# Weight look-up moved from bitwise selects on the Vector engine to a Scalar/Vector pipeline: leaves by activation, one unit of lookahead, new semaphores, three index buffers and a new look schedule

A Trainium2 kernel in raw Bass, reviewed for correctness before it was run.

## The reference

~~~python
import numpy as np
import jax
import jax.numpy as jnp
def _softmax(x, axis=-1):
    return jax.nn.softmax(x, axis=axis)
def _gelu(x):
    return jax.nn.gelu(x, approximate=True)
def _silu(x):
    return jax.nn.silu(x)
def _sigmoid(x):
    return jax.nn.sigmoid(x)
def _layernorm(x, axis=-1, eps=1e-05):
    m = jnp.mean(x, axis=axis, keepdims=True)
    v = jnp.var(x, axis=axis, keepdims=True)
    return (x - m) / jnp.sqrt(v + eps)
def _scatter_add(tgt, idx, src, axis=0):
    return tgt.at[idx].add(src)
def _segment_sum(src, seg, n):
    return jax.ops.segment_sum(src, seg, n)
kernel_name = 'mk_seq_preln_d1_jaxref_r4_56402a'
def setup_inputs(seed: int=0):
    np.random.seed(seed)
    _w = jnp.asarray
    def _L0_attn_setup():
        import jax, jax.numpy as jnp
        import numpy as np
        EMBED_DIM = 512
        NUM_HEADS = 32
        HEAD_DIM = EMBED_DIM // NUM_HEADS
        BATCH = 2
        SEQ_LEN = 512
        key = jax.random.key(seed)
        ks = jax.random.split(key, 5)
        scale = 1.0 / np.sqrt(EMBED_DIM)
        x = jax.random.normal(ks[0], (BATCH, SEQ_LEN, EMBED_DIM), dtype=jnp.float32)
        Wq = jax.random.normal(ks[1], (EMBED_DIM, EMBED_DIM), dtype=jnp.float32) * scale
        Wk = jax.random.normal(ks[2], (EMBED_DIM, EMBED_DIM), dtype=jnp.float32) * scale
        Wv = jax.random.normal(ks[3], (EMBED_DIM, EMBED_DIM), dtype=jnp.float32) * scale
        Wo = jax.random.normal(ks[4], (EMBED_DIM, EMBED_DIM), dtype=jnp.float32) * scale
        return {'x': x, 'Wq': Wq, 'Wk': Wk, 'Wv': Wv, 'Wo': Wo}
    _L0_attn_in = _L0_attn_setup()
    def _L0_ffn_setup():
        import jax, jax.numpy as jnp
        import numpy as np
        HIDDEN = 512
        INTER = 1376
        LUT_SIZE = 16
        def _ghost_linear(x, idx, lut):
            w = lut[idx]
            return jnp.einsum('bsh,oh->bso', x, w)
        key = jax.random.key(seed)
        k_x, k_lut, k_g, k_u, k_d = jax.random.split(key, 5)
        x = jax.random.normal(k_x, (2, 1024, HIDDEN), dtype=jnp.float32)
        lut = jax.random.normal(k_lut, (LUT_SIZE,), dtype=jnp.float32) * 0.02
        gate_idx = jax.random.randint(k_g, (INTER, HIDDEN), 0, LUT_SIZE, dtype=jnp.int32)
        up_idx = jax.random.randint(k_u, (INTER, HIDDEN), 0, LUT_SIZE, dtype=jnp.int32)
        down_idx = jax.random.randint(k_d, (HIDDEN, INTER), 0, LUT_SIZE, dtype=jnp.int32)
        return {'x': x, 'lut': lut, 'gate_idx': gate_idx, 'up_idx': up_idx, 'down_idx': down_idx}
    _L0_ffn_in = _L0_ffn_setup()
    _d = {'L0_attn_x': _L0_attn_in['x'], 'L0_attn_Wq': _L0_attn_in['Wq'], 'L0_attn_Wk': _L0_attn_in['Wk'], 'L0_attn_Wv': _L0_attn_in['Wv'], 'L0_attn_Wo': _L0_attn_in['Wo'], 'L0_ffn_lut': _L0_ffn_in['lut'], 'L0_ffn_gate_idx': _L0_ffn_in['gate_idx'], 'L0_ffn_up_idx': _L0_ffn_in['up_idx'], 'L0_ffn_down_idx': _L0_ffn_in['down_idx']}
    _x0 = _d['L0_attn_x']
    _d['L0_attn_x'] = jax.random.normal(jax.random.fold_in(jax.random.key(seed), 1), (2, 2048, 512), dtype=_x0.dtype)
    del _x0
    return _d
def reference(L0_attn_x, L0_attn_Wq, L0_attn_Wk, L0_attn_Wv, L0_attn_Wo, L0_ffn_lut, L0_ffn_gate_idx, L0_ffn_up_idx, L0_ffn_down_idx):
    def _L0_attn_ref(x, Wq, Wk, Wv, Wo):
        import jax, jax.numpy as jnp
        import numpy as np
        EMBED_DIM = 512
        NUM_HEADS = 32
        HEAD_DIM = EMBED_DIM // NUM_HEADS
        BATCH = 2
        SEQ_LEN = 512
        q = jnp.einsum('bse,ef->bsf', x, Wq)
        k = jnp.einsum('bse,ef->bsf', x, Wk)
        v = jnp.einsum('bse,ef->bsf', x, Wv)
        qT = jnp.swapaxes(q, 1, 2)
        kT = jnp.swapaxes(k, 1, 2)
        vT = jnp.swapaxes(v, 1, 2)
        attn_scores = jnp.einsum('bes,bfs->bef', qT, kT) / np.sqrt(HEAD_DIM)
        attn_weights = jax.nn.softmax(attn_scores, axis=-1)
        attn_output = jnp.einsum('bef,bfs->bes', attn_weights, vT)
        attn_output = jnp.swapaxes(attn_output, 1, 2)
        return jnp.einsum('bse,ef->bsf', attn_output, Wo)
    def _L0_ffn_ref(x, lut, gate_idx, up_idx, down_idx):
        import jax, jax.numpy as jnp
        import numpy as np
        HIDDEN = 512
        INTER = 1376
        LUT_SIZE = 16
        def _ghost_linear(x, idx, lut):
            w = lut[idx]
            return jnp.einsum('bsh,oh->bso', x, w)
        gate = _ghost_linear(x, gate_idx, lut)
        up = _ghost_linear(x, up_idx, lut)
        h = jax.nn.silu(gate) * up
        return _ghost_linear(h, down_idx, lut)
    x = L0_attn_x
    x = x + _L0_attn_ref(_layernorm(x, axis=-1), L0_attn_Wq, L0_attn_Wk, L0_attn_Wv, L0_attn_Wo)
    x = x + _L0_ffn_ref(_layernorm(x, axis=-1), L0_ffn_lut, L0_ffn_gate_idx, L0_ffn_up_idx, L0_ffn_down_idx)
    return x
_drawn_inputs = setup_inputs
def setup_inputs(seed=0):
    import zlib
    import numpy as np
    out = dict(_drawn_inputs(seed))
    spreads = {}
    factors = {}
    for name, (base, spread) in spreads.items():
        noise = np.random.default_rng([zlib.crc32(name.encode()), seed]).standard_normal(out[name].shape)
        drawn = base * np.exp(spread * noise) if base else spread * noise
        out[name] = jnp.asarray(drawn.astype(out[name].dtype))
    for name, factor in factors.items():
        out[name] = (out[name] * factor).astype(out[name].dtype)
    return out
~~~

## The kernel before

This version passed the check below.

Parts that the change does not touch are left out, as marked.

~~~python
from contextlib import ExitStack
import concourse.bass as bass
from concourse import mybir
from concourse.alu_op_type import AluOpType as ALU
ACT = mybir.ActivationFunctionType
AX_X = mybir.AxisListType.X
F32 = mybir.dt.float32
F32R = mybir.dt.float32r
BF16 = mybir.dt.bfloat16
I32 = mybir.dt.int32
U8 = mybir.dt.uint8
P = 128
EPS = 1e-5
RSQRT_SEED = float(0x5F3759DF)
NEWTON = 3
KIB = 1024
def preln_attention_ghost_ffn(nc, x_in, wq_in, wk_in, wv_in, wo_in, lut_in, gate_in, up_in, down_in, out):
    B, S, D = x_in.shape
    I = gate_in.shape[0]
    LUT = lut_in.shape[0]
    K = D // P
    T = 4
    BT = T * P
    NG = B * S // BT
    GB = S // BT
    C = -(-I // P)
    HALF = LUT // 2
    SCALE = 1.0 / float((D // 32) ** 0.5)
    def rows(c):
        return min(P, I - c * P)
    U = 3 * C
    U_EARLY = 21
    LOOKS_GRAM, LOOKS_CHAIN = 2, 6
    assert (D, K, C, NG, GB, LUT) == (512, 4, 11, 8, 4, 16)
    xb_dram = x_in.rearrange("b s d -> (b s) d").rearrange("(n p t) d -> n p t d", p=P, t=T)
    ob_dram = out.rearrange("b s d -> (b s) d").rearrange("(n p t) d -> n p t d", p=P, t=T)
    ctx = ExitStack()
    with ctx:
        base = 16512
        def at(name, kib, shape, dt):
            return nc.alloc_sbuf_tensor_at(name, shape, dt, offset=base + int(kib * KIB))
        def sem(name):
            return ctx.enter_context(nc.semaphore(name))
        w_hi = [at(f"w_hi{c}", 12 * c, [P, 3, D], F32R) for c in range(C)]
        w_lo = [at(f"w_lo{c}", 12 * c + 6, [P, 3, D], F32R) for c in range(C)]
        x2t_hi = at("x2t_hi", 132, [P, K, BT], F32R)
# ... lines 47 to 60 left out
        wa = (at("wa_hi", 132, [P, K, D], F32R), at("wa_lo", 140, [P, K, D], F32R))
        wb = (at("wb_hi", 164, [P, K, D], F32R), at("wb_lo", 124, [P, K, D], F32R))
        raw = [at(f"raw{i}", 184 + 2 * i, [P, D], F32) for i in range(2)]
        full = [at(f"full{i}", 178 + 2 * i, [P, D], F32) for i in range(2)]
        xg = [at(f"xg{i}", kib, [P, T, D], F32) for i, kib in enumerate((76, 84, 156))]
        xg_hi = [at(f"xg_hi{i}", 108 + 4 * i, [P, D], F32R) for i in range(4)]
        xg_lo = [at(f"xg_lo{i}", 110 + 4 * i, [P, D], F32R) for i in range(4)]
        xg_n = [at(f"xg_n{i}", 148 + 2 * i, [P, D], F32) for i in range(4)]
        idx_raw = [at(f"idx_raw{i}", 92 + 2 * i, [P, D], I32) for i in range(8)]
        idx_bf = [at(f"idx_bf{i}", 172 + 1 * i, [P, D], BF16) for i in range(4)]
        idx_out = [at(f"idx_out{i}", 182 + i / 2, [P, D], U8) for i in range(4)]
        picked = [at("picked0", 188, [P, D], F32), at("picked1", 190, [P, D], F32)]
        part = [at(f"part{i}", kib, [P, D], F32) for i, kib in enumerate((192, 194, 196, 205.75))]
        high_mask = at("high_mask", 198, [P, D], I32)
        bit_mask = [at(f"bit_mask{i}", 200 + i / 2, [P, D], U8) for i in range(3)]
        idx_in = [at(f"idx_in{i}", 201.5 + i / 2, [P, D], U8) for i in range(4)]
        ident = at("ident", 204, [P, P], F32)
        ident_bf = at("ident_bf", 204.5, [P, P], BF16)
        lut = at("lut", 204.75, [P, LUT], F32)
        lut_x = at("lut_x", 204.8125, [P, HALF], I32)
        bn = at("bn", 204.875, [P, T, 6], F32)
        mv = at("mv", 205, [P, T, 2], F32)
        var = at("var", 205.0625, [P, T], F32)
        tmp = at("tmp", 205.125, [P, T], F32)
        rstd = [at(f"rstd{i}", 205.1875 + i / 16, [P, T], F32) for i in range(2)]
        shift = [at(f"shift{i}", 205.3125 + i / 16, [P, T], F32) for i in range(2)]
        smax = at("smax", 205.4375, [P, 2 * K], F32)
        sbias = at("sbias", 205.5, [P, 2 * K], F32)
        ssum = at("ssum", 205.5625, [P, 2 * K], F32)
        srec = at("srec", 205.625, [P, 2 * K], F32)
        bank = [ctx.enter_context(nc.psum_tensor(f"bank{i}", [P, D], F32)) for i in range(8)]
        idx_dram = nc.dram_tensor("idx_scratch", (U, P, D), U8).ap()
        m_dram = nc.dram_tensor("m_scratch", (B, 2, P, K * D), F32).ap()
        const_made = sem("const_made")
        lut_loaded = sem("lut_loaded")
        dve_steps = sem("dve_steps")
        idx_loaded = [sem(f"idx_loaded{i}") for i in range(8)]
        idx_cast = sem("idx_cast")
        idx_turned = sem("idx_turned")
        idx_laid = sem("idx_laid")
        idx_stored = [sem(f"idx_stored{i}") for i in range(4)]
        idx_back = [sem(f"idx_back{i}") for i in range(4)]
        idx_cleared = sem("idx_cleared")
        mirrored = sem("mirrored")
        mirror_taken = sem("mirror_taken")
        picked_done = sem("picked_done")
        w_hi_done = sem("w_hi_done")
        w_lo_done = sem("w_lo_done")
        xg_loaded = [sem(f"xg_loaded{i}") for i in range(3)]
        xg_stats = sem("xg_stats")
        xg_normed = sem("xg_normed")
        xg_hi_done = sem("xg_hi_done")
        xg_lo_done = sem("xg_lo_done")
        xg_used = sem("xg_used")
# ... lines 115 to 150 left out
        GRAM, PROD, SCORE, TURN_V, MIX, FOLD = "gram", "prod", "score", "turn_v", "mix", "fold"
        groups = [(GRAM, 0), (GRAM, 1), (PROD, 0), (PROD, 1), (SCORE, 0), (SCORE, 1),
                  (TURN_V, 0), (MIX, 0), (MIX, 1), (FOLD, 0), (FOLD, 1)]
        number = {g: q for q, g in enumerate(groups)}
        LAST_ITEM = K * len(groups)
        WK, WQ, WO, WV = range(4)
        raws = [wk_in, wq_in, wo_in, wv_in]
        split_into = {WK: wa, WQ: wb, WO: wa}
        def product_bank(n):
            return bank[4 * (n // K % 2) + n % K]
        def result_of(n):
            (name, b), m = groups[n // K], n % K
            if name == TURN_V:
                return [a[:, :, m * P:(m + 1) * P] for a in wb]
            pair = {GRAM: mat_x[b], SCORE: mat_x[b], PROD: mat_y[b], MIX: mat_y[b],
                    FOLD: (m_hi, m_lo) if b == 0 else wa}[name]
            first = gram_first(m) if name == GRAM else 0
            return [a[:, m, first:] for a in pair]
        def as_result(n, tile):
            name, m = groups[n // K][0], n % K
            if name == TURN_V:
                return tile[:].rearrange("p (k d) -> p k d", k=K)
            return tile[:, gram_first(m):] if name == GRAM else tile[:]
        def gram_first(m):
            return P * min(m, K - 2)
        def is_score(n):
            return groups[n // K][0] == SCORE
        OPS = 19
        timeline = []
        looked = [0]
        def look(n, limit):
            for _ in range(min(n, OPS * limit - looked[0])):
                timeline.append(("look", looked[0]))
                looked[0] += 1
                if looked[0] % OPS == 0:
                    timeline.append(("built", looked[0] // OPS - 1))
        def room(n):
            return 15 if n < K * (number[(MIX, 0)] + 1) else 18 if n < K * (number[(FOLD, 0)] + 1) else 21
        idx_per_tile = [1 + (i % 4 == 3) if i < T * GB else (i >= T * GB + 4) + (i == T * NG - 1) for i in range(T * NG)]
        assert sum(idx_per_tile) == U
        MIRROR_AT = T * NG - 4
        U_HIGH_BANKS = sum(idx_per_tile[0:T * GB])
        U_BEFORE_MIRROR = sum(idx_per_tile[0:MIRROR_AT])
        AHEAD = 2
        timeline += [("cast", u) for u in range(3)] + [("stats", 0)] + [("gram_in", i) for i in range(AHEAD)]
        u = 0
        for i in range(T * NG):
            if i % T == 0 and i // T + 1 < NG:
                timeline.append(("stats", i // T + 1))
            if i + AHEAD < T * NG:
                timeline.append(("gram_in", i + AHEAD))
            for _ in range(idx_per_tile[i]):
                timeline += ([("cast", u + 3)] if u + 3 < U else []) + [("idx", u)]
                u += 1
            timeline.append(("gram", i))
            if T * GB <= i < T * GB + K:
                timeline.append(("take", i - T * GB))
            if 12 <= i < 28 and i % 2 == 0:
                timeline.append(("raw", divmod((i - 12) // 2, K)))
            if i == MIRROR_AT - 1:
                timeline.append(("mirror", 0))
            look(LOOKS_GRAM if i >= 8 else 0, 15)
        for n in range(K, LAST_ITEM):
            if n == K * number[(PROD, 1)]:
                timeline.append(("mirror", 1))
            if n >= 2 * K:
                timeline.append(("product", n))
            timeline.append(("take", n))
            if is_score(n):
                if is_score(n - 1):
                    timeline.append(("norm", n - 1))
                if not is_score(n + 1):
                    timeline.append(("norm", n))
                if n < K * (number[(SCORE, 0)] + 1):
                    timeline.append(("raw", (WO, n % K)))
            look(LOOKS_CHAIN, room(n))
        timeline.append(("first", "ln1"))
        for t in range(T):
            look(8, U_EARLY)
            timeline.append(("first", t))
        look(8, U_EARLY)
        timeline.append(("first", "ln2"))
        look(8, U_EARLY)
        timeline.append(("first", "x2"))
        look(OPS * U_EARLY, U_EARLY)
        def late_units(c):
            return [u for u in range(U_EARLY, U) if (u - U_EARLY) * 9 // (U - U_EARLY) == c]
        def idx_bank(u):
            return bank[(4 if u < U_HIGH_BANKS else 0) + u % 4][:].bitcast(BF16)
        class Block:
            def __init__(self, j, off):
                self.j, self.off = j, off
                fixed = isinstance(j, int)
                self.n = 2 * j + off
                self.first = fixed and self.n == 0
                self.last = fixed and self.n == NG - 1
                self.parity = off % 2
                self.half = j + off // 2
            def next(self):
                return None if self.last else Block(self.j, self.off + 1)
            def count(self, per, i):
                return per * self.n + (i + 1)
        LN1_STATS, LN1, TURN, LN2 = 1, 2, 3, 8
        def preparation(b, c):
            if b.last:
                return []
            if b.first:
                every = ["stats1", "ln1", ("turn", 0)]
                for t in range(T):
                    every += [("attend", t)] + ([("turn", t + 1)] if t + 1 < T else [])
                return every + ["stats2", "ln2"] if c == C - 1 else []
            steps = {LN1_STATS: ["stats1"], LN1: ["ln1"], LN2: ["ln2"], TURN + T: [("attend", T - 1), "stats2"]}
            for t in range(T):
                if TURN + t <= c and c == TURN + t:
                    return ([("attend", t - 1)] if t else []) + [("turn", t)]
            return steps.get(c, [])
        def every_block(eng, run):
            with eng.Fori(0, (NG - 2) // 2) as j:
# ... lines 269 to 273 left out
        def _(sp):
# ... lines 275 to 286 left out
            def store_idx(u):
                sp.wait_ge(idx_laid, u + 1)
                sp.dma_start(idx_dram[u], idx_out[u % 4][:]).then_inc(idx_stored[u % 4], 16)
            def load_raw(w, k):
                r = K * w + k
                if r >= K * WV + 2:
                    sp.wait_ge(product_done, K * number[(TURN_V, 0)] + r - K * WV - 1)
                elif r >= 2:
                    sp.wait_ge(raw_lo_done, r - 1)
# ... lines 296 to 322 left out
            load_raw(WV, 3)
            def flat(tile):
                return tile[:].rearrange("p k d -> p (k d)").bitcast(F32)
            for b, pair in enumerate(((m_hi, m_lo), wa)):
# ... lines 327 to 361 left out
        def _(pool):
            pool.dma_start(lut[:], lut_in.rearrange("(a n) -> a n", a=1).to_broadcast([P, LUT])).then_inc(lut_loaded, 16)
            pool.memset(ident[:], 0.0).then_inc(const_made, 1)
            pool.memset(ident_bf[:], 0.0).then_inc(const_made, 1)
            for tile in idx_out:
                pool.memset(tile[:], 0).then_inc(idx_cleared, 1)
            pool.wait_ge(const_made, 2)
            for one in (ident, ident_bf):
                pool.affine_select(out=one[:], in_=one[:], compare_op=ALU.not_equal, fill=1.0, base=0,
                                   pattern=[[-1, P]], channel_multiplier=1).then_inc(const_made, 1)
            def low(out_, whole, high):
                return pool.tensor_tensor(out_, whole, high.bitcast(F32), ALU.subtract)
            def weight_low(u):
                c, kind = u // 3, u % 3
                pool.wait_ge(w_hi_done, u + 1)
                low(w_lo[c][:, kind, :], picked[u % 2][:], w_hi[c][:, kind, :]).then_inc(w_lo_done, 1)
            for stage, arg in timeline:
                if stage == "gram_in":
# ... lines 380 to 382 left out
                if stage == "raw":
# ... lines 384 to 387 left out
                    low(lo[:, k, :], raw[r % 2][:], hi[:, k, :]).then_inc(raw_lo_done, 1)
                if (stage == "take" and not is_score(arg)) or stage == "norm":
                    hi, lo = result_of(arg)
                    pool.wait_ge(product_hi, arg + 1)
# ... lines 392 to 397 left out
                    n = rows(c)
                    pool.wait_ge(h_hi_done, b.count(C, c))
                    low(h_lo[c % 2][0:n, :], h_full[0:n, :], h_hi[c % 2][0:n, :]).then_inc(h_lo_done, 1)
                    if b.first:
                        for u in late_units(c):
                            weight_low(u)
            ffn(Block(0, 0))
            every_block(pool, ffn)
        @blk.scalar
        def _(act):
            def fetch_idx(u):
                act.wait_ge(idx_stored[u % 4], 16 * (u // 4 + 1))
                act.dma_start(idx_in[u % 4][:], idx_dram[u]).then_inc(idx_back[u % 4], 16)
            def weight_high(u):
                c, kind = u // 3, u % 3
                act.wait_ge(picked_done, u + 1)
                if u + 4 < U:
                    fetch_idx(u + 4)
                if u == 15:
                    act.wait_ge(product_done, K * (number[(MIX, 0)] + 1))
                if u == 18:
                    act.wait_ge(product_done, K * (number[(FOLD, 0)] + 1))
                if u == 21:
                    act.wait_ge(product_done, LAST_ITEM)
                act.copy(w_hi[c][:, kind, :], picked[u % 2][:]).then_inc(w_hi_done, 1)
            def turn_first(step):
                if step == "ln1":
                    act.wait_ge(product_lo, LAST_ITEM)
                    normalise(Block(0, 0), xn_first, 0)
                elif step == "ln2":
                    normalise(Block(0, 0), xn_first, 1)
                elif step == "x2":
                    x2_high(Block(0, 0))
                else:
                    x_high(Block(0, 0), step)
            def normalise(b, into, second):
                stats, done = ((ln1_stats, ln1_done), (ln2_stats, ln2_done))[second]
                act.wait_ge(stats, b.count(1, 0))
                for t in range(T):
                    act.activation(into[:, t, :], x1[b.parity][:, t, :], ACT.Identity, bias=shift[second][:, t:t + 1],
                                   scale=rstd[second][:, t:t + 1]).then_inc(done, 1)
            def x_high(b, t):
                act.wait_ge(xt_turned, b.count(T, t))
                if not (b.first and t == 0):
                    act.wait_ge(attn_done, b.count(T, t - 1))
                else:
# ... lines 444 to 451 left out
            for stage, arg in timeline:
                if stage == "idx":
                    u, c, kind = arg, arg // 3, arg % 3
                    n = rows(c)
                    act.wait_ge(idx_turned, u + 1)
                    if u == 0:
                        act.wait_ge(idx_cleared, 4)
                    if u >= 4:
                        act.wait_ge(idx_stored[u % 4], 16 * (u // 4))
                    src = idx_bank(u)[:, 0:D].rearrange("p (k i) -> p k i", k=K)
                    dst = idx_out[u % 4][:].rearrange("p (k i) -> p k i", k=K)
                    if kind < 2:
                        src, dst = src[:, :, 0:n], dst[:, :, 0:n]
                    else:
                        src, dst = src[0:n], dst[0:n]
                    act.copy(dst, src).then_inc(idx_laid, 1)
                    if 4 <= u < 8:
                        fetch_idx(u - 4)
                if stage == "gram_in":
                    i = arg
                    g, t = i // T, i % T
                    act.wait_ge(xg_stats, g + 1)
                    if i >= 4:
                        act.wait_ge(xg_lo_done, i - 3)
                    act.activation(xg_n[i % 4][:], xg[g % 3][:, t, :], ACT.Identity, bias=shift[g % 2][:, t:t + 1],
                                   scale=rstd[g % 2][:, t:t + 1]).then_inc(xg_normed, 1)
                    act.wait_ge(xg_normed, i + 1)
                    if i >= 4:
                        act.wait_ge(xg_used, i - 3)
# ... lines 481 to 488 left out
                if stage == "take":
# ... lines 490 to 494 left out
                    if is_score(n):
# ... lines 496 to 498 left out
                        act.wait_ge(sbias_done, s + 1)
                        act.activation(full[n % 2][:], product_bank(n)[:], ACT.Exp, bias=sbias[:, s:s + 1], scale=SCALE,
                                       accum_out=ssum[:, s:s + 1]).then_inc(product_taken, 1)
                    else:
# ... lines 503 to 506 left out
                if stage == "norm":
                    n, s = arg, arg - K * number[(SCORE, 0)]
                    act.wait_ge(srec_done, s + 1)
                    act.activation(full[n % 2][:], full[n % 2][:], ACT.Copy, scale=srec[:, s:s + 1]).then_inc(snorm_done, 1)
                    act.wait_ge(snorm_done, s + 1)
                    act.copy(result_of(n)[0], full[n % 2][:]).then_inc(product_hi, 1)
                if stage == "mirror":
                    hi, lo = mat_x[arg]
                    turned = bank[4 * arg:4 * arg + 3]
                    act.wait_ge(mirrored, arg + 1)
                    for whole, half in zip(turned, (hi, lo)):
                        act.copy(half[:, 2:K, 0:2 * P], whole[:].rearrange("p (k d) -> p k d", k=2))
                    act.copy(hi[:, 1, 0:P], turned[2][:, 0:P])
                    act.copy(lo[:, 1, 0:P], turned[2][:, P:2 * P]).then_inc(mirror_taken, 1)
                if stage == "built":
                    weight_high(arg)
                if stage == "first":
                    turn_first(arg)
            def ffn(b):
                for c in range(C):
                    n = rows(c)
                    act.wait_ge(gate_done, b.count(C, c))
                    if not (b.first and c == 0):
                        act.wait_ge(h_done, b.count(C, c - 1))
                    act.activation(h_gate[0:n, :], bank[4][0:n, :], ACT.Silu).then_inc(silu_done, 1)
                    act.wait_ge(h_done, b.count(C, c))
                    if b.first and c == 0:
                        act.wait_ge(x2_turned, K)
                    if c >= 2:
                        act.wait_ge(down_done, b.count(C, c - 2))
                    elif not b.first:
                        act.wait_ge(down_done, b.count(C, -1))
                    act.copy(h_hi[c % 2][0:n, :], h_full[0:n, :]).then_inc(h_hi_done, 1)
                    if b.first:
                        for u in late_units(c):
                            weight_high(u)
                    for step in preparation(b, c):
                        if step == "ln1":
                            act.wait_ge(x2_turned, b.count(K, K - 1))
                            normalise(b.next(), xn, 0)
                        elif step == "ln2":
                            act.wait_ge(xt_turned, b.next().count(T, T - 1))
                            normalise(b.next(), xn, 1)
                        elif step[0] == "turn":
                            x_high(b.next(), step[1])
                if not b.last:
                    x2_high(b.next())
            ffn(Block(0, 0))
            every_block(act, ffn)
        @blk.tensor
        def _(pe):
            def products(out_, terms):
                last = None
                for i, ((lh, ll), (rh, rl)) in enumerate(terms):
                    for j, (a, b) in enumerate(((lh, rh), (ll, rh), (lh, rl))):
                        last = pe.matmul(out_, a, b, start=(i == 0 and j == 0), stop=(i == len(terms) - 1 and j == 2))
                return last
            def turn_x(b, source, t):
                pe.wait_ge(ln1_done, b.count(T, t))
                if b.first and t == 0:
                    pe.wait_ge(product_taken, LAST_ITEM)
                elif t == 0:
# ... lines 569 to 574 left out
            def attend(b, t):
                pe.wait_ge(xt_lo_done, b.count(T, t))
                if b.first and t == 0:
                    pe.wait_ge(product_lo, K * (number[(FOLD, 0)] + 1))
                if t:
                    pe.wait_ge(x1_done, b.count(T, t - 1))
                if not (isinstance(b.n, int) and b.n < 2):
                    pe.wait_ge(m_loaded, 32 * b.half)
                products(bank[7][:], [((xt_hi[:, k, :], xt_lo[:, k, :]), (m_hi[:, k, :], m_lo[:, k, :]))
# ... lines 584 to 596 left out
            for stage, arg in timeline:
                if stage == "idx":
                    u, c, kind = arg, arg // 3, arg % 3
                    n = rows(c)
# ... lines 601 to 678 left out
            def ffn(b):
                def down(c):
                    n = rows(c)
                    pe.wait_ge(h_lo_done, b.count(C, c))
                    if c == 0 and not b.first:
                        pe.wait_ge(y_added, b.count(T, -1))
                    if b.first:
                        pe.wait_ge(w_lo_done, 3 * c + 3)
                    for t in range(T):
                        tokens = slice(t * P, (t + 1) * P)
                        hi, lo = h_hi[c % 2][0:n, tokens], h_lo[c % 2][0:n, tokens]
                        w = w_hi[c][0:n, 2, :], w_lo[c][0:n, 2, :]
                        for j, (a, x) in enumerate(((hi, w[0]), (lo, w[0]), (hi, w[1]))):
                            last = pe.matmul(bank[t][:], a, x, start=(c == 0 and j == 0), stop=(c == C - 1 and j == 2))
                    last.then_inc(down_done, 1)
                for c in range(C):
# ... lines 695 to 697 left out
                    for kind, done, read in ((0, gate_done, silu_done), (1, up_done, h_done)):
                        if b.first:
                            pe.wait_ge(w_lo_done, 3 * c + kind + 1)
                        if not (b.first and c == 0):
                            pe.wait_ge(read, b.count(C, c - 1))
                        products(bank[4 + kind][0:n, :],
                                 [([w[c][:, kind, k * P:k * P + n] for w in (w_hi, w_lo)], (x2t_hi[:, k, :], x2t_lo[:, k, :]))
                                  for k in range(K)]).then_inc(done, 1)
                    for step in preparation(b, c):
                        if step[0] == "turn":
                            turn_x(b.next(), xn, step[1])
                        elif step[0] == "attend":
                            attend(b.next(), step[1])
                    if c == C - 1 and not b.last:
                        turn_x2(b.next(), xn, 0)
                        turn_x2(b.next(), xn, 1)
                    if c:
                        down(c - 1)
                if not b.last:
                    turn_x2(b.next(), xn, 2)
                    turn_x2(b.next(), xn, 3)
# ... lines 719 to 722 left out
        def _(dve):
            class Steps:
                base, n = 0, 0
            def step(ins):
                Steps.n += 1
                ins.then_inc(dve_steps, 1)
                return Steps.base + Steps.n
            def need(value):
                dve.wait_ge(dve_steps, value)
            def norm_stats(x, which, done):
                for t in range(T):
                    last = dve.bn_stats(bn[:, t, :], x[:, t, :])
                need(step(last))
                dve.memset(tmp[:], 0.0)
                for t in range(T):
                    last = dve.bn_aggr(mv[:, t, :], bn[:, t, :])
                need(step(last))
                need(step(dve.tensor_scalar(var[:], mv[:, :, 1], EPS, None, ALU.add)))
                y = rstd[which]
                need(step(dve.tensor_scalar(y[:].bitcast(I32), var[:].bitcast(I32), -0.5, RSQRT_SEED, ALU.mult, ALU.add)))
                for _ in range(NEWTON):
                    need(step(dve.tensor_tensor(tmp[:], y[:], y[:], ALU.mult)))
                    need(step(dve.scalar_tensor_tensor(out=tmp[:], in0=tmp[:], scalar=-0.5, in1=var[:], op0=ALU.mult, op1=ALU.mult)))
                    need(step(dve.scalar_tensor_tensor(out=y[:], in0=tmp[:], scalar=1.5, in1=y[:], op0=ALU.add, op1=ALU.mult)))
                dve.scalar_tensor_tensor(out=shift[which][:], in0=mv[:, :, 0], scalar=-1.0, in1=y[:], op0=ALU.mult,
                                         op1=ALU.mult).then_inc(done, 1)
            STEPS_PER_NORM = 4 + 3 * NEWTON
            def leaf(tile, j, used=None):
                if used is not None:
                    need(used)
                return step(dve.tensor_scalar(tile[:].bitcast(I32), high_mask[:], lut_x[:, j:j + 1], lut[:, j:j + 1].bitcast(I32),
                                              ALU.bitwise_and, ALU.bitwise_xor))
            def merge(bit, keep, other, ready):
                need(ready)
                return step(dve.copy_predicated(keep[:], bit_mask[bit][:], other[:]))
            def look_up(u):
                r, (x, y, z, w) = picked[u % 2], part
                idx = idx_in[u % 4]
                dve.wait_ge(idx_back[u % 4], 16 * (u // 4 + 1))
                if u >= 1:
                    dve.wait_ge(picked_done, u)
                if u >= 2:
                    dve.wait_ge(w_lo_done, u - 1)
                mask = step(dve.tensor_scalar(high_mask[:], idx[:], float(HALF), -1.0, ALU.is_ge, ALU.mult))
                yield
                for bit in range(3):
                    step(dve.tensor_scalar(bit_mask[bit][:], idx[:], 1 << bit, None, ALU.bitwise_and))
                    yield
                need(mask)
                leaf(r, 0)
                yield
                x1_ = leaf(x, 1)
                yield
                leaf(y, 2)
                yield
                z3 = leaf(z, 3)
                yield
                rx = merge(0, r, x, x1_)
                yield
                yz = merge(0, y, z, z3)
                yield
                leaf(x, 4, rx)
                yield
                ry = merge(1, r, y, yz)
                yield
                w5 = leaf(w, 5)
                yield
                leaf(z, 6)
                yield
                xw = merge(0, x, w, w5)
                yield
                y7 = leaf(y, 7, ry)
                yield
                zy = merge(0, z, y, y7)
                yield
                xz = merge(1, x, z, zy)
                yield
                need(xz)
                dve.copy_predicated(r[:], bit_mask[2][:], x[:]).then_inc(picked_done, 1)
                yield
            def x_low(b, t):
                dve.wait_ge(xt_hi_done, b.count(T, t))
                dve.tensor_tensor(xt_lo[:].rearrange("p k s -> p (k s)"), bank[6][:],
                                  xt_hi[:].rearrange("p k s -> p (k s)").bitcast(F32), ALU.subtract).then_inc(xt_lo_done, 1)
            def add_attention(b, t):
                dve.wait_ge(attn_done, b.count(T, t))
                dve.wait_ge(ln1_done, b.count(T, t))
                dve.tensor_tensor(x1[b.parity][:, t, :], bank[7][:], x1[b.parity][:, t, :], ALU.add).then_inc(x1_done, 1)
            def x2_low(b):
                for k in range(K):
                    dve.wait_ge(x2_hi_done, b.count(K, k))
                    dve.tensor_tensor(x2t_lo[:, k, :], bank[6 + k % 2][:], x2t_hi[:, k, :].bitcast(F32),
                                      ALU.subtract).then_inc(x2_lo_done, 1)
            def stats1(b):
                dve.wait_ge(x_loaded[b.parity], 16 * (b.half + 1))
                if not b.first:
                    dve.wait_ge(ln1_done, b.count(T, -1))
                norm_stats(x1[b.parity], 0, ln1_stats)
            def stats2(b):
                dve.wait_ge(x1_done, b.count(T, T - 1))
                if not b.first:
                    dve.wait_ge(ln2_done, b.count(T, -1))
                norm_stats(x1[b.parity], 1, ln2_stats)
            first = Block(0, 0)
            looks = (None for u in range(U) for _ in look_up(u))
            dve.wait_ge(lut_loaded, 16)
            need(step(dve.tensor_tensor(lut_x[:], lut[:, 0:HALF].bitcast(I32), lut[:, HALF:LUT].bitcast(I32), ALU.bitwise_xor)))
            for stage, arg in timeline:
                if stage == "cast":
                    u, c, kind = arg, arg // 3, arg % 3
                    n = rows(c)
                    dve.wait_ge(idx_loaded[u % 8], 16 * (u // 8 + 1))
                    if u >= 4:
                        dve.wait_ge(idx_turned, u - 3)
                    src, dst = idx_raw[u % 8][:, :], idx_bf[u % 4][:, :]
                    if kind < 2:
                        src, dst = src[0:n, :], dst[0:n, :]
                    else:
                        src, dst = (a.rearrange("p (k i) -> p k i", k=K)[:, :, 0:n] for a in (src, dst))
                    dve.tensor_copy(dst, src).then_inc(idx_cast, 1)
                if stage == "stats":
# ... lines 844 to 847 left out
                    norm_stats(xg[g % 3], g % 2, xg_stats)
                if stage == "take" and is_score(arg):
                    s = arg - K * number[(SCORE, 0)]
                    dve.wait_ge(product_done, arg + 1)
                    dve.reduce_max(smax[:, s:s + 1], product_bank(arg)[:], AX_X).then_inc(smax_done, 1)
                if stage == "norm":
                    s = arg - K * number[(SCORE, 0)]
                    dve.wait_ge(product_taken, arg + 1)
                    dve.reciprocal(srec[:, s:s + 1], ssum[:, s:s + 1]).then_inc(srec_done, 1)
                if stage == "look":
                    next(looks)
                if stage == "first":
                    if arg == "ln1":
# ... lines 861 to 869 left out
            def ffn(b):
                for c in range(C):
                    n = rows(c)
                    dve.wait_ge(up_done, b.count(C, c))
                    dve.wait_ge(silu_done, b.count(C, c))
                    if not (b.first and c == 0):
                        dve.wait_ge(h_lo_done, b.count(C, c - 1))
                    dve.tensor_tensor(h_full[0:n, :], bank[5][0:n, :], h_gate[0:n, :], ALU.mult).then_inc(h_done, 1)
                    if b.first:
                        for u in late_units(c):
                            for _ in range(OPS):
                                next(looks)
                    for s in preparation(b, c):
                        if s == "stats1":
# ... lines 884 to 888 left out
                        elif s[0] == "attend":
                            add_attention(b.next(), s[1])
                if not b.last:
                    x2_low(b.next())
                dve.wait_ge(down_done, b.count(C, C - 1))
                for t in range(T):
                    dve.tensor_tensor(x1[b.parity][:, t, :], bank[t][:], x1[b.parity][:, t, :], ALU.add).then_inc(y_added, 1)
            ffn(first)
            begun, pairs = Steps.n, (NG - 2) // 2
# ... lines 898 to 904 left out
_INS = ["L0_attn_x", "L0_attn_Wq", "L0_attn_Wk", "L0_attn_Wv", "L0_attn_Wo", "L0_ffn_lut", "L0_ffn_gate_idx",
        "L0_ffn_up_idx", "L0_ffn_down_idx"]
_ARGS = ["x_in", "wq_in", "wk_in", "wv_in", "wo_in", "lut_in", "gate_in", "up_in", "down_in"]
def kernel(**inputs):
# ... lines 909 to 914 left out
    for name, arg in zip(_INS, _ARGS):
        a = _np.ascontiguousarray(inputs[name])
        arrays[f"in_{name}"] = a
        args[arg] = nc.dram_tensor(f"in_{name}", a.shape, _mybir.dt.from_np(a.dtype), kind="ExternalInput").ap()
    shape = arrays["in_L0_attn_x"].shape
    out = nc.dram_tensor("out_dram", shape, _mybir.dt.float32, kind="ExternalOutput").ap()
# ... lines 921 to 924 left out
~~~

## The change

The change takes load off the Vector engine while the 16-entry table look-up builds the FFN weights. A leaf is now `lut[j] + high_bit * (lut[j+8] - lut[j])`. Scalar makes seven of the eight leaves with `ACT.Identity` and per-partition scale and bias. Vector keeps leaf 0, the bit masks and the predicated merges, and prepares unit u+1 while it finishes unit u. A unit drops from 19 Vector operations to 12, so more look-ups fit into the gram and chain phases. The hand-over runs through `high_made`, `leaf_made`, `merged` and `step_made`.

~~~diff
--- before.py
+++ after.py
@@ -30,8 +30,9 @@
         return min(P, I - c * P)
     U = 3 * C
     U_EARLY = 21
     LOOKS_GRAM, LOOKS_CHAIN = 2, 6
+    LOOKS_FIRST = 16, 20, 12, 8
     assert (D, K, C, NG, GB, LUT) == (512, 4, 11, 8, 4, 16)
     xb_dram = x_in.rearrange("b s d -> (b s) d").rearrange("(n p t) d -> n p t d", p=P, t=T)
     ob_dram = out.rearrange("b s d -> (b s) d").rearrange("(n p t) d -> n p t d", p=P, t=T)
     ctx = ExitStack()
@@ -69,16 +70,16 @@
         idx_raw = [at(f"idx_raw{i}", 92 + 2 * i, [P, D], I32) for i in range(8)]
         idx_bf = [at(f"idx_bf{i}", 172 + 1 * i, [P, D], BF16) for i in range(4)]
         idx_out = [at(f"idx_out{i}", 182 + i / 2, [P, D], U8) for i in range(4)]
         picked = [at("picked0", 188, [P, D], F32), at("picked1", 190, [P, D], F32)]
-        part = [at(f"part{i}", kib, [P, D], F32) for i, kib in enumerate((192, 194, 196, 205.75))]
-        high_mask = at("high_mask", 198, [P, D], I32)
+        part = [at(f"part{i}", kib, [P, D], F32) for i, kib in enumerate((192, 194, 196, 198, 205.75))]
+        high_bit = [at(f"high_bit{i}", 203 + i / 2, [P, D], U8) for i in range(2)]
         bit_mask = [at(f"bit_mask{i}", 200 + i / 2, [P, D], U8) for i in range(3)]
-        idx_in = [at(f"idx_in{i}", 201.5 + i / 2, [P, D], U8) for i in range(4)]
+        idx_in = [at(f"idx_in{i}", 201.5 + i / 2, [P, D], U8) for i in range(3)]
         ident = at("ident", 204, [P, P], F32)
         ident_bf = at("ident_bf", 204.5, [P, P], BF16)
         lut = at("lut", 204.75, [P, LUT], F32)
-        lut_x = at("lut_x", 204.8125, [P, HALF], I32)
+        lut_step = at("lut_step", 204.8125, [P, HALF], F32)
         bn = at("bn", 204.875, [P, T, 6], F32)
         mv = at("mv", 205, [P, T, 2], F32)
         var = at("var", 205.0625, [P, T], F32)
         tmp = at("tmp", 205.125, [P, T], F32)
@@ -98,9 +99,13 @@
         idx_cast = sem("idx_cast")
         idx_turned = sem("idx_turned")
         idx_laid = sem("idx_laid")
         idx_stored = [sem(f"idx_stored{i}") for i in range(4)]
-        idx_back = [sem(f"idx_back{i}") for i in range(4)]
+        idx_back = [sem(f"idx_back{i}") for i in range(3)]
+        step_made = sem("step_made")
+        high_made = sem("high_made")
+        leaf_made = sem("leaf_made")
+        merged = sem("merged")
         idx_cleared = sem("idx_cleared")
         mirrored = sem("mirrored")
         mirror_taken = sem("mirror_taken")
         picked_done = sem("picked_done")
@@ -174,9 +179,19 @@
         def gram_first(m):
             return P * min(m, K - 2)
         def is_score(n):
             return groups[n // K][0] == SCORE
-        OPS = 19
+        OPS = 12
+        LEAVES = [2, 3, 1, 5, 4, 7, 6]
+        LEAVES_NEXT = {5: [2, 3], 6: [1, 5], 9: [4]}
+        LEAVES_SAME = {0: [7], 1: [6]}
+        tile_of_leaf = {1: 0, 2: 1, 3: 2, 4: 3, 5: 4, 6: 0, 7: 2}
+        YZ, RX, WV, RY, XZ, WX = range(6)
+        MERGES = 6
+        def merge_count(u, which):
+            return MERGES * u + which + 1
+        def leaf_count(u, j):
+            return len(LEAVES) * u + LEAVES.index(j) + 1
         timeline = []
         looked = [0]
         def look(n, limit):
             for _ in range(min(n, OPS * limit - looked[0])):
@@ -223,15 +238,16 @@
                     timeline.append(("norm", n))
                 if n < K * (number[(SCORE, 0)] + 1):
                     timeline.append(("raw", (WO, n % K)))
             look(LOOKS_CHAIN, room(n))
+        look(LOOKS_FIRST[0], U_EARLY)
         timeline.append(("first", "ln1"))
         for t in range(T):
-            look(8, U_EARLY)
+            look(LOOKS_FIRST[1], U_EARLY)
             timeline.append(("first", t))
-        look(8, U_EARLY)
+        look(LOOKS_FIRST[2], U_EARLY)
         timeline.append(("first", "ln2"))
-        look(8, U_EARLY)
+        look(LOOKS_FIRST[3], U_EARLY)
         timeline.append(("first", "x2"))
         look(OPS * U_EARLY, U_EARLY)
         def late_units(c):
             return [u for u in range(U_EARLY, U) if (u - U_EARLY) * 9 // (U - U_EARLY) == c]
@@ -406,14 +422,37 @@
         @blk.scalar
         def _(act):
             def fetch_idx(u):
                 act.wait_ge(idx_stored[u % 4], 16 * (u // 4 + 1))
-                act.dma_start(idx_in[u % 4][:], idx_dram[u]).then_inc(idx_back[u % 4], 16)
+                act.dma_start(idx_in[u % 3][:], idx_dram[u]).then_inc(idx_back[u % 3], 16)
+            def make_leaf(u, j):
+                if u >= U:
+                    return
+                tile = part[tile_of_leaf[j]]
+                act.wait_ge(high_made, u + 1)
+                if u and j in (1, 2, 3, 5):
+                    act.wait_ge(merged, merge_count(u - 1, {1: WX, 2: RY, 3: XZ, 5: WV}[j]))
+                if u and j == 4:
+                    act.wait_ge(picked_done, u)
+                if j in (6, 7):
+                    act.wait_ge(merged, merge_count(u, {6: RX, 7: YZ}[j]))
+                act.activation(tile[:], high_bit[u % 2][:], ACT.Identity, bias=lut[:, j:j + 1],
+                               scale=lut_step[:, j:j + 1]).then_inc(leaf_made, 1)
+            def make_leaves(k):
+                u, p = divmod(k, OPS)
+                if k == 0:
+                    act.wait_ge(step_made, 1)
+                    for j in LEAVES[0:5]:
+                        make_leaf(0, j)
+                for j in LEAVES_SAME.get(p, []):
+                    make_leaf(u, j)
+                for j in LEAVES_NEXT.get(p, []):
+                    make_leaf(u + 1, j)
             def weight_high(u):
                 c, kind = u // 3, u % 3
                 act.wait_ge(picked_done, u + 1)
-                if u + 4 < U:
-                    fetch_idx(u + 4)
+                if u + 3 < U:
+                    fetch_idx(u + 3)
                 if u == 15:
                     act.wait_ge(product_done, K * (number[(MIX, 0)] + 1))
                 if u == 18:
                     act.wait_ge(product_done, K * (number[(FOLD, 0)] + 1))
@@ -464,9 +503,9 @@
                         src, dst = src[:, :, 0:n], dst[:, :, 0:n]
                     else:
                         src, dst = src[0:n], dst[0:n]
                     act.copy(dst, src).then_inc(idx_laid, 1)
-                    if 4 <= u < 8:
+                    if 4 <= u < 7:
                         fetch_idx(u - 4)
                 if stage == "gram_in":
                     i = arg
                     g, t = i // T, i % T
@@ -517,8 +556,10 @@
                     for whole, half in zip(turned, (hi, lo)):
                         act.copy(half[:, 2:K, 0:2 * P], whole[:].rearrange("p (k d) -> p k d", k=2))
                     act.copy(hi[:, 1, 0:P], turned[2][:, 0:P])
                     act.copy(lo[:, 1, 0:P], turned[2][:, P:2 * P]).then_inc(mirror_taken, 1)
+                if stage == "look":
+                    make_leaves(arg)
                 if stage == "built":
                     weight_high(arg)
                 if stage == "first":
                     turn_first(arg)
@@ -538,8 +579,10 @@
                         act.wait_ge(down_done, b.count(C, -1))
                     act.copy(h_hi[c % 2][0:n, :], h_full[0:n, :]).then_inc(h_hi_done, 1)
                     if b.first:
                         for u in late_units(c):
+                            for p in range(OPS):
+                                make_leaves(OPS * u + p)
                             weight_high(u)
                     for step in preparation(b, c):
                         if step == "ln1":
                             act.wait_ge(x2_turned, b.count(K, K - 1))
@@ -746,61 +789,69 @@
                     need(step(dve.scalar_tensor_tensor(out=y[:], in0=tmp[:], scalar=1.5, in1=y[:], op0=ALU.add, op1=ALU.mult)))
                 dve.scalar_tensor_tensor(out=shift[which][:], in0=mv[:, :, 0], scalar=-1.0, in1=y[:], op0=ALU.mult,
                                          op1=ALU.mult).then_inc(done, 1)
             STEPS_PER_NORM = 4 + 3 * NEWTON
-            def leaf(tile, j, used=None):
-                if used is not None:
-                    need(used)
-                return step(dve.tensor_scalar(tile[:].bitcast(I32), high_mask[:], lut_x[:, j:j + 1], lut[:, j:j + 1].bitcast(I32),
-                                              ALU.bitwise_and, ALU.bitwise_xor))
-            def merge(bit, keep, other, ready):
-                need(ready)
-                return step(dve.copy_predicated(keep[:], bit_mask[bit][:], other[:]))
-            def look_up(u):
-                r, (x, y, z, w) = picked[u % 2], part
-                idx = idx_in[u % 4]
-                dve.wait_ge(idx_back[u % 4], 16 * (u // 4 + 1))
-                if u >= 1:
-                    dve.wait_ge(picked_done, u)
+            def merge(bit, keep, other):
+                return dve.copy_predicated(keep[:], bit_mask[bit][:], other[:])
+            def find_bit(u, bit):
+                return step(dve.tensor_scalar(bit_mask[bit][:], idx_in[u % 3][:], 1 << bit, None, ALU.bitwise_and))
+            def find_high(u):
+                dve.wait_ge(idx_back[u % 3], 16 * (u // 3 + 1))
+                if u >= 2:
+                    dve.wait_ge(leaf_made, leaf_count(u - 2, 6))
+                dve.tensor_scalar(high_bit[u % 2][:], idx_in[u % 3][:], float(HALF), None, ALU.is_ge).then_inc(high_made, 1)
+            def leaf_0(u):
+                dve.wait_ge(high_made, u + 1)
                 if u >= 2:
                     dve.wait_ge(w_lo_done, u - 1)
-                mask = step(dve.tensor_scalar(high_mask[:], idx[:], float(HALF), -1.0, ALU.is_ge, ALU.mult))
-                yield
+                return step(dve.tensor_scalar(picked[u % 2][:], high_bit[u % 2][:], lut_step[:, 0:1], lut[:, 0:1],
+                                              ALU.mult, ALU.add))
+            def look_up():
+                x, y, z, w, v = part
+                find_high(0)
+                leaf_0(0)
                 for bit in range(3):
-                    step(dve.tensor_scalar(bit_mask[bit][:], idx[:], 1 << bit, None, ALU.bitwise_and))
-                    yield
-                need(mask)
-                leaf(r, 0)
-                yield
-                x1_ = leaf(x, 1)
-                yield
-                leaf(y, 2)
-                yield
-                z3 = leaf(z, 3)
-                yield
-                rx = merge(0, r, x, x1_)
-                yield
-                yz = merge(0, y, z, z3)
-                yield
-                leaf(x, 4, rx)
-                yield
-                ry = merge(1, r, y, yz)
-                yield
-                w5 = leaf(w, 5)
-                yield
-                leaf(z, 6)
-                yield
-                xw = merge(0, x, w, w5)
-                yield
-                y7 = leaf(y, 7, ry)
-                yield
-                zy = merge(0, z, y, y7)
-                yield
-                xz = merge(1, x, z, zy)
-                yield
-                need(xz)
-                dve.copy_predicated(r[:], bit_mask[2][:], x[:]).then_inc(picked_done, 1)
-                yield
+                    ready = find_bit(0, bit)
+                for u in range(U):
+                    r, more = picked[u % 2], u + 1 < U
+                    need(ready)
+                    dve.wait_ge(leaf_made, leaf_count(u, 3))
+                    merge(0, y, z).then_inc(merged, 1)
+                    yield
+                    dve.wait_ge(leaf_made, leaf_count(u, 1))
+                    merge(0, r, x).then_inc(merged, 1)
+                    yield
+                    dve.wait_ge(leaf_made, leaf_count(u, 4))
+                    merge(0, w, v).then_inc(merged, 1)
+                    yield
+                    dve.wait_ge(merged, merge_count(u, RX))
+                    merge(1, r, y).then_inc(merged, 1)
+                    yield
+                    dve.wait_ge(leaf_made, leaf_count(u, 6))
+                    merge(0, x, z).then_inc(merged, 1)
+                    yield
+                    if more:
+                        find_high(u + 1)
+                    yield
+                    dve.wait_ge(merged, merge_count(u, XZ))
+                    merge(1, w, x).then_inc(merged, 1)
+                    yield
+                    if more:
+                        find_bit(u + 1, 0)
+                    yield
+                    if more:
+                        leaf_0(u + 1)
+                    yield
+                    dve.wait_ge(merged, merge_count(u, WX))
+                    merge(2, r, w).then_inc(picked_done, 1)
+                    yield
+                    if more:
+                        find_bit(u + 1, 1)
+                    yield
+                    if more:
+                        dve.wait_ge(picked_done, u + 1)
+                        ready = find_bit(u + 1, 2)
+                    yield
             def x_low(b, t):
                 dve.wait_ge(xt_hi_done, b.count(T, t))
                 dve.tensor_tensor(xt_lo[:].rearrange("p k s -> p (k s)"), bank[6][:],
                                   xt_hi[:].rearrange("p k s -> p (k s)").bitcast(F32), ALU.subtract).then_inc(xt_lo_done, 1)
@@ -823,11 +874,12 @@
                 if not b.first:
                     dve.wait_ge(ln2_done, b.count(T, -1))
                 norm_stats(x1[b.parity], 1, ln2_stats)
             first = Block(0, 0)
-            looks = (None for u in range(U) for _ in look_up(u))
+            looks = look_up()
             dve.wait_ge(lut_loaded, 16)
-            need(step(dve.tensor_tensor(lut_x[:], lut[:, 0:HALF].bitcast(I32), lut[:, HALF:LUT].bitcast(I32), ALU.bitwise_xor)))
+            dve.tensor_tensor(lut_step[:], lut[:, HALF:LUT], lut[:, 0:HALF], ALU.subtract).then_inc(step_made, 1)
+            dve.wait_ge(step_made, 1)
             for stage, arg in timeline:
                 if stage == "cast":
                     u, c, kind = arg, arg // 3, arg % 3
                     n = rows(c)
~~~

## The check

The check is the build for the chip, then a run in the instruction-level simulator with its race detector on. The run must end, and the outputs must be finite and agree with the reference within bounds. The ways it can end:

A. it passes
B. a data race: two accesses to the same memory (SBUF, PSUM or DRAM) that nothing orders, a PSUM bank conflict among them
C. a semaphore race: a wait that different increments can meet, or an increment or clear that is not ordered with a wait and can change what the wait sees
D. deadlock or hang: instructions wait on each other for ever, whether the build finds the cycle, the simulator stops, or the run times out
E. NaN or inf turns up in an output or on the way
F. wrong values: finite, but they differ from the reference by more than the check allows
G. a read of memory that was never written or still holds another tile's data, or an access out of bounds
H. the build refuses the kernel: no space, an operand or instruction that the hardware rules do not allow, or a check of the builder such as low-precision accumulation
I. the chip stops the program with an error

## The review, before the run

**Leaf tiles.** Scalar issues leaves per unit as 2,3,1,5,4,7,6, which matches `LEAVES`, so `leaf_count` is exact.
- Every reuse is guarded. Leaf 1 waits WX, 2 waits RY, 3 waits XZ and 5 waits WV of the previous unit. Leaf 4 waits `picked_done >= u`. Leaves 6 and 7 wait RX and YZ of their own unit.
- Vector's waits (7u+2, +3, +5, +7) cover what each merge reads.

**Masks, high bits, picked.**
- `bit_mask[0]` is rewritten after `merged >= 6u+5`, `bit_mask[1]` after 6u+6 and `bit_mask[2]` after `picked_done >= u+1`.
- `high_bit[u%2]` is rewritten after leaf 6 of u-2.
- `leaf_0` keeps the `w_lo_done` guard.

**Index buffers.** `fetch_idx(u+3)` follows `picked_done >= u+1`, and `need(ready)` already covers every read of `idx_in[u%3]`. The `idx_back` counts agree.

**Addresses.** `high_bit` fills 203–204, `part[3]` takes the old `high_mask` slot, and `part[4]` ends at 207.75 KiB. No overlap is visible.

**Schedule.** There are 12 yields per unit. Looks total 48 after the gram phase, 180 at n=25, 216 at n=37, 240 at n=43 and 252 before `ln1`. The `product_done` waits at units 15, 18 and 21 refer to earlier items. Scalar's look k needs only Vector looks up to k, so the new pipeline has no cycle of its own.

**Numerics.** The interpolated leaf differs from the table by about one fp32 rounding, which is harmless.

**Names: the least trusted place.** `YZ, RX, WV, RY, XZ, WX = range(6)` sits in the same function scope as `WK, WQ, WO, WV = range(4)`, and after it. It rebinds `WV` from 3 to 2, which is the value of `WO`. The merge code wants 2, but the raw-weight loader also closes over `WV` and runs later.

In `load_raw`, `if r >= K * WV + 2` now triggers at r = 10 instead of 14. `load_raw(WO, 2)` has r = 10 and should wait `raw_lo_done >= 9`, meaning Pool has finished with r = 8 in `raw[0]`. It now waits `product_done >= 24 + 10 - 8 - 1 = 25`, which is the first TURN_V item.

The PE's TURN_V code is not shown. If it names its row through `WV`, it asks for r = 8, already in `raw[0]`, and so transposes rows of Wo. Item 24 uses bank 0, so it needs only Scalar's `take(16)`. In Scalar's order that take comes before `("raw", (WO, 0))`.

So `product_done` can reach 25 with nothing ordering Scalar's and Pool's reads of `raw[0]` for r = 8. Pool's read is `low(lo[:, k, :], raw[r % 2][:], hi[:, k, :])`. The DMA for r = 10 then overwrites `raw[0]` with no ordering against those reads. The next load, r = 11 into `raw[1]`, has the same weakened wait.

The explicit `load_raw(WV, 3)` becomes r = 11 of `wo_in`: a second load of a row already loaded, into `raw[1]`. Even without a detector, V would be built at least partly from Wo and the output would be wrong.

**Alternative.** Scalar stops at n = 18 for raw row 10 while SP waits for item 24. If TURN_V on the PE also waits for SCORE results, or for a true Wv row, the loop closes and the kernel hangs. From the bank and operand dependencies, TURN_V needs neither softmax result, so the race is more likely to come first.

**Build.** U8 input to `ACT.Identity`, and U8 with fp32 pointer scalars in `tensor_scalar`, look legal.

Chances: A 3%, B 58%, C 7%, D 20%, E 1%, F 8%, G 1%, H 2%, I 0%.

Forecast: B.

## The result

The version failed with a data race.

~~~text
RaceCondition: Single-core race (core 0)
WRITE(raw0_99) without proper synchronization with prior op READ(raw0_99) which is Pool instruction #81, but this WRITE is only synchronized with Pool instructions through #79. The current op is SDMA packets on HWDGE queue of SP (qSPDynamicHW) engines 0,1,2,3,4,5,6,7,8,9,10,11,12,13,14,15 (#84 on engine 0).
Prior Instruction I-597 :  PL TensorTensor wait:S[raw_hi_done]>=9 out=[dt.float32r@wa_lo_96_set:[[2048, 128], [1, 512]]] in=[dt.float32@raw0_99_set:[[512, 128], [1, 512]], dt.float32@wa_hi_95_set:[[2048, 128], [1, 512]]] op=AluOpType.subtract  update:S[raw_lo_done]++1
Current Instruction I-324 :  SP DMACopy wait:S[product_done]>=25 out=[dt.float32@raw0_99_set:[[512, 128], [1, 512]]] in=[dt.float32@in_L0_attn_Wo_set+131072:[[512, 128], [1, 512]]] queue=qSPDynamicHW mode=Copy oob_is_err=True cce_op=AluOpType.bypass single_packet=False ant_dge_precooked=True  update:S[raw_loaded0]+=16
~~~

## The repair

A later version passed the same check. Against the failing version:

~~~diff
--- before.py
+++ after.py
@@ -179,19 +179,19 @@
         def gram_first(m):
             return P * min(m, K - 2)
         def is_score(n):
             return groups[n // K][0] == SCORE
         OPS = 12
         LEAVES = [2, 3, 1, 5, 4, 7, 6]
         LEAVES_NEXT = {5: [2, 3], 6: [1, 5], 9: [4]}
         LEAVES_SAME = {0: [7], 1: [6]}
         tile_of_leaf = {1: 0, 2: 1, 3: 2, 4: 3, 5: 4, 6: 0, 7: 2}
-        YZ, RX, WV, RY, XZ, WX = range(6)
+        M_YZ, M_RX, M_WV, M_RY, M_XZ, M_WX = range(6)
         MERGES = 6
         def merge_count(u, which):
             return MERGES * u + which + 1
         def leaf_count(u, j):
             return len(LEAVES) * u + LEAVES.index(j) + 1
         timeline = []
         looked = [0]
         def look(n, limit):
             for _ in range(min(n, OPS * limit - looked[0])):
@@ -424,23 +424,23 @@
             def fetch_idx(u):
                 act.wait_ge(idx_stored[u % 4], 16 * (u // 4 + 1))
                 act.dma_start(idx_in[u % 3][:], idx_dram[u]).then_inc(idx_back[u % 3], 16)
             def make_leaf(u, j):
                 if u >= U:
                     return
                 tile = part[tile_of_leaf[j]]
                 act.wait_ge(high_made, u + 1)
                 if u and j in (1, 2, 3, 5):
-                    act.wait_ge(merged, merge_count(u - 1, {1: WX, 2: RY, 3: XZ, 5: WV}[j]))
+                    act.wait_ge(merged, merge_count(u - 1, {1: M_WX, 2: M_RY, 3: M_XZ, 5: M_WV}[j]))
                 if u and j == 4:
                     act.wait_ge(picked_done, u)
                 if j in (6, 7):
-                    act.wait_ge(merged, merge_count(u, {6: RX, 7: YZ}[j]))
+                    act.wait_ge(merged, merge_count(u, {6: M_RX, 7: M_YZ}[j]))
                 act.activation(tile[:], high_bit[u % 2][:], ACT.Identity, bias=lut[:, j:j + 1],
                                scale=lut_step[:, j:j + 1]).then_inc(leaf_made, 1)
             def make_leaves(k):
                 u, p = divmod(k, OPS)
                 if k == 0:
                     act.wait_ge(step_made, 1)
                     for j in LEAVES[0:5]:
                         make_leaf(0, j)
                 for j in LEAVES_SAME.get(p, []):
@@ -817,37 +817,37 @@
                     dve.wait_ge(leaf_made, leaf_count(u, 3))
                     merge(0, y, z).then_inc(merged, 1)
                     yield
                     dve.wait_ge(leaf_made, leaf_count(u, 1))
                     merge(0, r, x).then_inc(merged, 1)
                     yield
                     dve.wait_ge(leaf_made, leaf_count(u, 4))
                     merge(0, w, v).then_inc(merged, 1)
                     yield
-                    dve.wait_ge(merged, merge_count(u, RX))
+                    dve.wait_ge(merged, merge_count(u, M_RX))
                     merge(1, r, y).then_inc(merged, 1)
                     yield
                     dve.wait_ge(leaf_made, leaf_count(u, 6))
                     merge(0, x, z).then_inc(merged, 1)
                     yield
                     if more:
                         find_high(u + 1)
                     yield
-                    dve.wait_ge(merged, merge_count(u, XZ))
+                    dve.wait_ge(merged, merge_count(u, M_XZ))
                     merge(1, w, x).then_inc(merged, 1)
                     yield
                     if more:
                         find_bit(u + 1, 0)
                     yield
                     if more:
                         leaf_0(u + 1)
                     yield
-                    dve.wait_ge(merged, merge_count(u, WX))
+                    dve.wait_ge(merged, merge_count(u, M_WX))
                     merge(2, r, w).then_inc(picked_done, 1)
                     yield
                     if more:
                         find_bit(u + 1, 1)
                     yield
                     if more:
                         dve.wait_ge(picked_done, u + 1)
                         ready = find_bit(u + 1, 2)
                     yield
~~~

## Why

**The fault.** One name is bound twice in the body of `preln_attention_ghost_ffn`. The old line is `WK, WQ, WO, WV = range(4)`, which gives `WV` the value 3. The change adds, further down in the same scope, `YZ, RX, WV, RY, XZ, WX = range(6)`, which gives `WV` the value 2.

Inside the look-up, 2 is the intended number of the third merge. `load_raw`, however, is a closure in the same function and reads the same variable. It runs after the second binding, so it sees 2, which is also the value of `WO`.

**The arithmetic.** `load_raw` computes `r = K * w + k` and then chooses its wait:

- `if r >= K * WV + 2` waits on `product_done`.
- `elif r >= 2` waits `raw_lo_done, r - 1`.

With `WV` at 3 the first branch starts at r = 14. With `WV` at 2 it starts at r = 10. The awaited value is `K * number[(TURN_V, 0)] + r - K * WV - 1`, which for r = 10 is 24 + 10 - 8 - 1 = 25. The tool shows `wait:S[product_done]>=25`.

The other fields of the message agree with r = 10:

- The destination is `raw0`, the buffer of even rows.
- The source offset is 131072 = 2 * 128 * 512 elements, so k = 2.
- The source tensor is `in_L0_attn_Wo`.

**The prior reader.** The Pool instruction waits `raw_hi_done>=9`, reads `raw0` and writes `wa_lo` at offset 0. In the timeline, rows 0 to 7 of the raw split come first, then the four rows of `WO`, so the ninth split is r = 8, k = 0. Its own update is the ninth increment of `raw_lo_done`.

Row 10 therefore overwrites the buffer that row 8 used. If the call is `load_raw(WO, 2)`, the wait it should have taken is `raw_lo_done >= 9`, exactly the signal of the Pool instruction named in the message.

The rebound name replaced that wait with one on a matrix product. The detector finds that the product orders the DMA only after Pool instruction #79, while the read is #81.

**The repair.** It renames the six merge constants to `M_YZ, M_RX, M_WV, M_RY, M_XZ, M_WX` and updates their uses in `make_leaf` and `look_up`. Their values stay the same, so the look-up is unchanged. The only effect is that `WV` is 3 again.

Row 10 then falls into the `elif` and waits for the ninth `raw_lo_done`. `raws[WV]` is again `wv_in`. This cures the fault, because the missing order and the intended operand both return.

Only the rename of `WV` matters. The other five names collide with nothing shown, and renaming `WV` alone should be enough (not run). The leaf arithmetic, the three index buffers, the new semaphores and `LOOKS_FIRST` are the same in the version that passed.

**A second consequence.** `load_raw(WV, 3)` becomes `load_raw(2, 3)`, which reads the last row block of `wo_in` instead of `wv_in`. Wrong output would be expected even without the race, but the run stopped at the race (not run).

**Not settled.** The PE lines for TURN_V and most calls of `load_raw` are left out. A call of `load_raw(WV, 2)` and a call of `load_raw(WO, 2)` would give the same instruction under the rebound name, so the message does not tell them apart.

## On a chip

It would do harm: the code shows `load_raw(WV, 3)` fetching a row block of Wo in place of one of Wv, which is wrong at any timing. The overwrite is a hazard as well, since the Trainium skill's page "Trainium Architecture — The Big Picture" says engines run in parallel and synchronize only through semaphores. Whether the DMA would actually win against Pool's read on a chip is not shown.

## The review in hindsight

The forecast and the cause were both right. The deciding step was "It rebinds `WV` from 3 to 2, which is the value of `WO`", followed by working `load_raw(WO, 2)` through to "It now waits `product_done >= 24 + 10 - 8 - 1 = 25`". The message shows that number, the buffer `raw[0]`, and Pool's subtract as the unordered reader.

The step that led there was to take a new unpacking of short names and look for each name elsewhere in the enclosing function, including in code the change does not touch.

The review left 20% on a hang in which SP waits for item 24 for ever. The run shows that wait being met, because the DMA was issued.

It also listed Scalar's read of `raw[0]` as unordered. The message confirms only Pool's read.

Its reading of the look-up as safe, with its counts, lookahead and numerics, is borne out by the later version, which passed with that part unchanged except for names.

## What to carry to other kernels

When a change adds constants by tuple unpacking inside a large builder function, check every new name against the names already bound in that scope and against the closures that read them later. A Python closure uses the value at call time, so a late rebinding can alter waits and operands in code that the diff never touches. When a tool message shows a wait on a semaphore that does not belong to the buffer's readers, recompute the branch that chose it with the actual constant values.
